# A change to a kernel

A Trainium2 kernel in raw Bass. Each change is traced through the code before it is run; then its result is given, and at the end why.

## The inputs

The reference program's inputs, by name, type and shape:

~~~text
x: float32 [32, 64, 512]
ctx_4096: float32 [32, 64, 512]
L0_xattn_Wq: float32 [64, 64]
L0_xattn_bq: float32 [64]
L0_xattn_Wk: float32 [64, 64]
L0_xattn_bk: float32 [64]
L0_xattn_Wv: float32 [64, 64]
L0_xattn_bv: float32 [64]
L0_xattn_Wo: float32 [64, 64]
L0_xattn_bo: float32 [64]
L0_ffn_w_gate: float32 [1376, 512]
L0_ffn_w_up: float32 [1376, 512]
L0_ffn_w_down: float32 [512, 1376]
L0_ffn_s_gate: float32 [1]
L0_ffn_s_up: float32 [1]
L0_ffn_s_down: float32 [1]
L1_xattn_Wq: float32 [512, 64]
L1_xattn_Wk: float32 [512, 64]
L1_xattn_Wv: float32 [512, 64]
L1_xattn_Wo: float32 [64, 512]
L1_xattn_bo: float32 [64]
L1_xattn_g: float32 [1, 64, 1]
L1_ffn_W: float32 [512, 512]
L1_ffn_b: float32 [512]
L1_ffn_A: float32 [512, 32]
L1_ffn_Bmat: float32 [32, 512]
L1_ffn_LiMEs: float32 [8, 32]
~~~

## The kernel

This version passes the check below. Parts that the changes do not touch are left out, as marked.

~~~python
import math
from contextlib import ExitStack
import concourse.bass as bass
from concourse import mybir
from concourse.alu_op_type import AluOpType as ALU
F32, F16, BF16 = mybir.dt.float32, mybir.dt.float16, mybir.dt.bfloat16
ACT = mybir.ActivationFunctionType
X = mybir.AxisListType.X
P = 128
D = 64
L = 512
HEADS = L // D
NC = L // P
BATCHES = 32
TILES = BATCHES * D // P
HALF = (slice(0, D), slice(D, P))
# ... lines 17 to 24 left out
LN_SCALE = 24
CTX0 = 80 * (TILES // 2)
def chunk(ap, c, n=P):
    return ap[:, c * n:(c + 1) * n]
def exists(i, n):
    return not isinstance(i, int) or 0 <= i < n
def wait(eng, sem, value):
    if not isinstance(value, int) or value > 0:
        eng.wait_ge(sem, value)
# ... lines 34 to 53 left out
class Scope:
    def __init__(self, nc, ctx, tag):
        self.nc, self.ctx, self.tag = nc, ctx, tag
    def sb(self, name, shape, dt=F32):
        return self.ctx.enter_context(self.nc.sbuf_tensor(f"{self.tag}_{name}", shape, dt))
    def ps(self, name, shape, dt=F32):
        return self.ctx.enter_context(self.nc.psum_tensor(f"{self.tag}_{name}", shape, dt))
# ... lines 61 to 73 left out
def row_rstd(k, n, start):
    r = k.rs
    def on_vector(dve):
        start(dve)
        dve.tensor_scalar(r.v[:, :], k.mv[:, :, 1], EPS, None, ALU.add).then_inc(r.v_ok, 1)
        dve.wait_ge(r.y_ok, n + 1)
# ... lines 80 to 87 left out
    def on_scalar(act):
        act.wait_ge(r.v_ok, n + 1)
        act.activation(r.ln[:, :], r.v[:, :], ACT.Ln).then_inc(r.ln_ok, 1)
        act.wait_ge(r.ln_ok, n + 1)
        act.activation(r.y[:, :], r.ln[:, :], ACT.Exp, scale=-0.5).then_inc(r.y_ok, 1)
    return on_vector, on_scalar
def setup(nc, a, k):
    with ExitStack() as ctx:
# ... lines 96 to 101 left out
        psW = s.ps("psW", [P, 512])
# ... lines 103 to 123 left out
        def _(act):
            act.dma_start(brow[0:1, 0, :], a["bq0"].unsqueeze(0)).then_inc(k.b_in, 16)
            act.dma_start(brow[0:1, 1, :], a["bk0"].unsqueeze(0)).then_inc(k.b_in, 16)
            for n, w in enumerate((a["Wq0"], a["Wk0"], a["Wv0"], a["Wo0"])):
                for h in range(2):
                    act.dma_start(w_two[HALF[h], n, :], w).then_inc(w_in, 16)
            for h in range(2):
                act.dma_start(k.bv2[HALF[h], :], a["bv0"].unsqueeze(1)).then_inc(w_in, 16)
                act.dma_start(k.bo2[HALF[h], :], a["bo0"].unsqueeze(1)).then_inc(w_in, 16)
# ... lines 133 to 135 left out
            for h in range(2):
                act.activation(k.wT0[HALF[h], :, h * D:(h + 1) * D],
                               psW[0:D, :].rearrange("p (n m) -> p n m", n=4)[:, :, h * D:(h + 1) * D],
                               ACT.Copy).then_inc(wT_ok, 1)
# ... lines 140 to 154 left out
        def _(dve):
            consts = ((k.ones, 1.0), (k.ones32, 1.0), (k.bias_rows[0], 0.0), (k.bias_rows[1], 0.0),
                      (k.bias_rows[2], 0.0), (k.blk, 0.0), (k.m_round, ROUND), (k.m_minus, -ROUND),
                      (k.half_ln, 0.5 * LN_SCALE * math.log(2.0)))
# ... lines 159 to 161 left out
            for h in range(2):
                dve.memset(k.blk[HALF[h], h * D:(h + 1) * D], 1.0).then_inc(const_ok, 1)
            dve.wait_ge(ident_ok, 2)
            dve.tensor_copy(k.ident16[:, :], k.ident[:, :]).then_inc(const_ok, 1)
# ... lines 166 to 198 left out
        def _(pe):
            pe.wait_ge(ident_ok, 1)
            pe.wait_ge(w_in, 16 * 12)
            for n in range(4):
                mm = pe.transpose(chunk(psW, n)[0:D, :], w_two[:, n, :], k.ident[:, :])
            mm.then_inc(w_ps, 1)
def later_loads(nc, a, k):
    late = k.late
    loads = [(late.brow[0:1, :], a["b1"].unsqueeze(0))]
    for h in range(2):
        loads.append((k.bo1[HALF[h], :], a["bo1"].unsqueeze(1)))
        loads.append((k.g8[HALF[h], :], a["g1"].rearrange("a d b -> (a d) b")))
# ... lines 211 to 262 left out
def later_weights(s, k, ps):
# ... lines 264 to 268 left out
    def on_scalar(act):
        for n, w in enumerate((k.wq_hi, k.wk_hi)):
            act.wait_ge(tr, 2 + n)
            act.activation(w[:, :], ps[n][:, :], ACT.Copy).then_inc(out1, 1)
        act.activation(k.A_hi[:, :, :], late.A4[:, :, :], ACT.Copy, scale=W_SCALE).then_inc(out1, 1)
        for i in range(NC):
            act.wait_ge(tr, 5 + i)
            act.activation(k.WT_hi[:, i, :], ps[WT_BANK[i]][:, :], ACT.Copy, scale=W_SCALE).then_inc(out1, 1)
    def on_vector(dve):
        dve.wait_ge(tr, 1)
        dve.tensor_copy(late.wo1T[:, :, :], ps[6][:, 0:NC * D].rearrange("p (n m) -> p n m", n=NC)).then_inc(out0, 1)
        for n, (hi, lo) in enumerate(((k.wq_hi, k.wq_lo), (k.wk_hi, k.wk_lo))):
            dve.wait_ge(out1, n + 1)
            dve.tensor_tensor(lo[:, :], ps[n][:, :], hi[:, :], ALU.subtract).then_inc(out0, 1)
        dve.wait_ge(tr, 4)
        for r in range(2):
            for b, rows in enumerate(HALF):
                dve.tensor_scalar(k.wv_wo[rows, r:HEADS:2, b * D:(b + 1) * D],
                                  ps[2 + r][0:D, :].rearrange("p (h m) -> p h m", h=HEADS)[:, r:HEADS:2, :],
# ... lines 288 to 291 left out
        for i in range(NC):
            dve.wait_ge(out1, 4 + i)
            dve.scalar_tensor_tensor(out=k.WT_lo[:, i, :], in0=ps[WT_BANK[i]][:, :], scalar=W_SCALE,
                                     in1=k.WT_hi[:, i, :], op0=ALU.mult, op1=ALU.subtract).then_inc(out0, 1)
    def on_tensor(pe):
        for c in range(NC):
            mm = pe.transpose(ps[6][:, c * D:(c + 1) * D], chunk(late.wo1, c), k.ident[0:D, 0:D])
        mm.then_inc(tr, 1)
        for n in range(2):
            for c in range(NC):
                mm = pe.transpose(chunk(ps[n], c), late.wdup[:, n, c, :], k.ident[:, :])
            mm.then_inc(tr, 1)
        pe.wait_ge(out0, 1)
        for h in range(HEADS):
            r = HALF[h % 2]
            mm = pe.matmul(ps[2 + h % 2][0:D, h * D:(h + 1) * D], late.wv1[r, h // 2, :], late.wo1T[r, h // 2, :],
                           start=True, stop=True)
        mm.then_inc(tr, 1)
        for i in range(NC):
            if i == 3:
                pe.wait_ge(out0, 2)
            for o in range(NC):
                mm = pe.transpose(chunk(ps[WT_BANK[i]], o), late.w_nat[:, o, i * P:(i + 1) * P], k.ident[:, :])
            mm.then_inc(tr, 1)
    return on_vector, on_scalar, on_tensor, out0, out1
def load_context0(sp, a, k, i, p):
# ... lines 318 to 320 left out
    for r in range(2):
        for b in range(2):
            sp.dma_start(k.ctx_h[p][HALF[r], b], par[i, r, :, b]).then_inc(k.ctx_in[p], 16)
def attention0(nc, a, k):
    with ExitStack() as ctx:
# ... lines 326 to 345 left out
        psQ, psK, psV, psS, psW, psO = (s.ps("ps" + n, [P, 512]) for n in "QKVSWO")
        (zero_ok, xn_ok, q_ps, k_ps, v_ps, s_ps, w_ps, o_ps, q_ok, k_ok, v_ok, mx_ok, sh_ok, ex_ok, sm_ok, rs_ok, pn_ok,
         wp_ok, x_ok, st_ok, mv_ok, ab_ok) = (s.sem(n) for n in (
             "zero_ok xn_ok q_ps k_ps v_ps s_ps w_ps o_ps q_ok k_ok v_ok mx_ok sh_ok ex_ok sm_ok rs_ok pn_ok "
# ... lines 350 to 402 left out
        def _(dve):
# ... lines 404 to 406 left out
            def step(i, p, j):
# ... lines 408 to 415 left out
                if exists(u, TILES):
                    dve.wait_ge(o_ps, u + 1)
# ... lines 418 to 425 left out
                if exists(i, TILES):
# ... lines 427 to 429 left out
                    for r in range(2):
                        dve.tensor_copy(k_t[HALF[r], :, :, r, :],
                                        psK[HALF[r], :].rearrange("p (c b e) -> p b c e", b=2, e=D)).then_inc(k_ok, 1)
# ... lines 433 to 442 left out
        def _(act):
# ... lines 444 to 450 left out
            def step(i, p, j, weights=False):
                t, u = i - 1, i - 2
                if exists(t, TILES):
                    act.wait_ge(sh_ok, t + 1)
                    wait(act, pn_ok, t)
                    act.activation(ex[:, :], sh[:, :], ACT.Exp, scale=D ** -0.5).then_inc(ex_ok, 1)
                weight_sum(i, 0, weights)
                if exists(i, TILES):
                    act.wait_ge(q_ps, i + 1)
                    act.activation(q_t[:, :], psQ[:, :], ACT.Copy).then_inc(q_ok, 1)
                    act.wait_ge(v_ps, i + 1)
                    act.wait_ge(zero_ok, 3)
                    for r in range(2):
                        act.activation(v_h[p][HALF[r], :, :, r, :],
                                       psV[HALF[r], :].rearrange("p (b c e) -> p b c e", b=2, e=D), ACT.Identity,
                                       bias=k.bv2[HALF[r], :]).then_inc(v_ok, 1)
                weight_sum(i, 1, weights)
                if exists(t, TILES):
                    act.wait_ge(w_ps, t + 1)
                    act.activation(wp[:, :], psW[:, :], ACT.Copy).then_inc(wp_ok, 1)
                weight_sum(i, 2, weights)
                if exists(u, TILES):
                    act.wait_ge(mv_ok, u + 2)
                    hold(act, ab_ok, u, k.passed)
                    act.activation(dump[:, :], k.x[:, u, :], ACT.Abs, scale=-1.0, bias=k.mv[:, u, 0:1],
# ... lines 476 to 488 left out
        def _(pe):
            def step(i, p, j):
                t = i - 1
                if exists(i, TILES):
# ... lines 493 to 495 left out
                    for c in range(NC):
                        mm = pe.matmul(chunk(psQ, c), chunk(xn[p], c), k.wT0[:, 0, :], start=False, stop=True,
                                       skip_group_check=True)
# ... lines 499 to 502 left out
                    for c in range(NC):
                        mm = pe.matmul(chunk(psK, c), chunk(ctx_n[p], c), k.wT0[:, 1, :], start=False,
                                       stop=True, skip_group_check=True)
# ... lines 506 to 509 left out
                if exists(t, TILES):
                    pe.wait_ge(pn_ok, t + 1)
                    for c in range(NC):
                        mm = pe.matmul(chunk(psW, c), chunk(pn, c), k.wT0[:, 3, :], start=True, stop=True)
                    mm.then_inc(w_ps, 1)
                if exists(i, TILES):
# ... lines 516 to 518 left out
                    for c in range(NC):
                        for b in range(2):
                            mm = pe.matmul(psS[HALF[b], c * P:(c + 1) * P], q_t[:, c * P + b * D:c * P + b * D + D],
                                           k_t[:, b, c, :, :], start=True, stop=True)
                    mm.then_inc(s_ps, 1)
                if exists(t, TILES):
# ... lines 525 to 527 left out
                    for c in range(NC):
                        for b in range(2):
                            mm = pe.matmul(psO[HALF[b], c * P:(c + 1) * P], wp[:, c * P + b * D:c * P + b * D + D],
                                           v_h[1 - p][:, b, c, :, :], start=True, stop=True)
                    mm.then_inc(o_ps, 1)
            sweep(pe, step, TILES, 1)
def ternary_weights(nc, a, k):
    with ExitStack() as ctx:
# ... lines 536 to 542 left out
        ps = [s.ps(f"ps{i}", [P, 512]) for i in range(8)]
        psT, psM = ps[0:6], ps[7]
# ... lines 545 to 547 left out
        vec_w, act_w, pe_w, out0, out1 = later_weights(s, k, ps)
# ... lines 549 to 577 left out
        def _(act):
# ... lines 579 to 581 left out
            for m in ON_ACT:
                n, w = pieces[m]
                act.activation(w, w, ACT.Identity, scale=inv[:, n:n + 1], bias=k.m_round[:, :]).then_inc(q1_act, 1)
# ... lines 585 to 654 left out
def feed_forward(nc, a, k):
    with ExitStack() as ctx:
# ... lines 657 to 674 left out
        psG = [s.ps(f"psG{i}", [P, 512]) for i in range(3)]
        psU = [s.ps(f"psU{i}", [P, 512]) for i in range(3)]
        psD = [s.ps(f"psD{p}", [P, 512]) for p in range(2)]
        (y_ok, yr_ok, xq_ok, g_ps, u_ps, r1_ok, r2_ok, h_ok, gm_ok, gd_ok, gi_ok, qs_ok, os_ok, hr_ok, hq_ok, pad_ok, d_ps, x_ok,
         st_ok, mv_ok) = (s.sem(n) for n in (
             "y_ok yr_ok xq_ok g_ps u_ps r1_ok r2_ok h_ok gm_ok gd_ok gi_ok qs_ok os_ok hr_ok hq_ok pad_ok d_ps x_ok "
# ... lines 681 to 710 left out
        def _(dve):
            def quantise(i):
                wait(dve, yr_ok, i)
                dve.tensor_scalar(y, k.x[:, i, :], k.mv[:, i, 0:1], k.s4[:, i:i + 1], ALU.subtract,
                                  ALU.mult).then_inc(y_ok, 1)
                dve.wait_ge(y_ok, i + 1)
# ... lines 717 to 721 left out
            def result(u):
                dve.wait_ge(d_ps, u + 1)
                dve.scalar_tensor_tensor(out=k.x[:, u, :], in0=psD[u % 2][:, :], scalar=os_[u % 4][:, :], in1=k.x[:, u, :],
                                         op0=ALU.mult, op1=ALU.add).then_inc(x_ok, 1)
# ... lines 726 to 754 left out
            for i in range(TILES + 3):
                u = i - 3
                for n in range(NB):
# ... lines 758 to 761 left out
                    if n == 0 and 0 <= u:
                        result(u)
# ... lines 764 to 768 left out
        def _(act):
            def gate(i, n):
                w = FFB[n][1] - FFB[n][0]
                act.wait_ge(g_ps, NB * i + n + 1)
                act.activation(r1[n][:, 0:w], psG[n][:, 0:w], ACT.Relu, scale=k.sg[:, i:i + 1]).then_inc(r1_ok, 1)
# ... lines 774 to 815 left out
def key_side(nc, a, k):
    with ExitStack() as ctx:
# ... lines 818 to 828 left out
        psK = [s.ps(f"psK{i}", [P, 2, 512]) for i in range(2)]
        psT = [s.ps(f"psT{b}", [P, 512]) for b in range(2)]
        psG = s.ps("psG", [P, 512])
        psM = s.ps("psM", [P, 512])
# ... lines 833 to 850 left out
        def _(dve):
# ... lines 852 to 867 left out
            def matrix(t):
                dve.wait_ge(rl_ok, t + 1)
                dve.wait_ge(m_ps, t + 1)
                dve.tensor_tensor(k.M[:, 2 * t:2 * t + 2, :, :], psM[:, :].rearrange("p (c b d) -> p b c d", b=2, d=D),
# ... lines 872 to 891 left out
        def _(act):
            def transposed(t):
                act.wait_ge(c_ps, t + 1)
                wait(act, g_ps, NC * (t - 1))
                act.activation(cT[t % 2][:, :, :].rearrange("p a b -> p (a b)"), psM[:, :], ACT.Copy).then_inc(cT_ok, 1)
# ... lines 897 to 907 left out
            for t in range(TILES + 1):
                for c in range(NC):
                    if t < TILES and c < NC - 1:
                        act.wait_ge(t_ps, 2 * NC * t + 2 * c + 1)
                        wait(act, g_ps, NC * (t - 1) + c + 1)
                        act.activation(eT[0][:, c, :], psT[0][:, :], ACT.Copy).then_inc(eT_act, 1)
                    if t + 1 + (c + 1) // NC < TILES:
                        exponentials(t + 1 + (c + 1) // NC, (c + 1) % NC)
                    if c == 0 and t > 0:
                        act.wait_ge(g_ps, NC * t)
                        wait(act, m_ps, t - 1)
                        act.activation(gT[:, :], psG[:, :], ACT.Copy).then_inc(gT_ok, 1)
                    if c == 1 and t + 1 < TILES:
                        transposed(t + 1)
        @block.tensor
        def _(pe):
            def context(t):
                pe.wait_ge(lo_ok, t + 1)
                wait(pe, M_ok, t - 2)
                for c in range(NC):
                    mm = pe.transpose(chunk(psM, c), chunk(cf[t % 2], c), k.ident[:, :])
                mm.then_inc(c_ps, 1)
            def keys(t, c):
                pe.wait_ge(lo_ok, t + 1)
                wait(pe, ek_ok, 2 * NC * t + 2 * c - 2)
                products = ((k.wk_hi, cs_hi[t % 2]), (k.wk_hi, cs_lo[t % 2]), (k.wk_lo, cs_hi[t % 2]))
                for n, (w, x) in enumerate(products):
                    for b in range(2):
                        mm = pe.matmul(psK[c % 2][:, b, :], w[HALF[b], c * P:(c + 1) * P], x[HALF[b], :],
                                       start=n == 0, stop=n == 2)
                mm.then_inc(k_ps, 1)
            def turn(t, j, b):
                pe.wait_ge(ek_ok, 2 * NC * t + 2 * NC)
                if b == 0 and j > 0:
                    pe.wait_ge(eT_act, (NC - 1) * t + j)
                else:
                    wait(pe, eT_dve, 5 * t - 1 if b == 0 else 5 * t + j)
                for c in range(NC):
                    mm = pe.transpose(chunk(psT[b], c), chunk(ek[t % 2][b][:, c, :], j), k.ident[:, :])
                mm.then_inc(t_ps, 1)
            def gather(t, j):
                if j == 0:
                    pe.wait_ge(cT_ok, t + 1)
                    wait(pe, gT_ok, t)
                if j < NC - 1:
                    pe.wait_ge(eT_act, (NC - 1) * t + j + 1)
                pe.wait_ge(eT_dve, 5 * t + j + 1 + j // (NC - 1))
                for b in range(2):
                    mm = pe.matmul(psG[HALF[b], :], cT[t % 2][:, j, b * D:(b + 1) * D], eT[b][:, j, :], start=j == 0,
                                   stop=j == NC - 1)
                mm.then_inc(g_ps, 1)
            def matrix(t):
                pe.wait_ge(gT_ok, t + 1)
                pe.wait_ge(cT_ok, min(t + 3, TILES))
                wait(pe, M_ok, t)
                for n in range(HEADS):
                    mm = pe.matmul(chunk(psM, n // 2)[HALF[n % 2], :], gT[:, n * D:(n + 1) * D], k.wv_wo[:, n, :],
                                   start=True, stop=True)
                mm.then_inc(m_ps, 1)
            for c in range(NC + 1):
                keys(c // NC, c % NC)
                if c == 0:
                    context(0)
            for t in range(TILES + 1):
                for c in range(NC):
                    if t + 1 + (c + 1) // NC < TILES:
                        keys(t + 1 + (c + 1) // NC, (c + 1) % NC)
                    if t < TILES:
                        turn(t, c, 0)
                        turn(t, c, 1)
                    if c > 0 and t < TILES:
                        gather(t, c - 1)
                    if c == 0 and t > 0:
                        gather(t - 1, NC - 1)
                    if c == 1 and t + 1 < TILES:
                        context(t + 1)
                    if c == 2 and t > 0:
                        matrix(t - 1)
def query_side(nc, a, k):
    with ExitStack() as ctx:
        s = Scope(nc, ctx, "query")
        gbo = s.sb("gbo", [P, 1])
        nmean = s.sb("nmean", [P, TILES])
        xn = s.sb("xn", [P, L])
        xs_hi = [s.sb(f"xs_hi{p}", [P, L], F16) for p in range(2)]
        xs_lo = [s.sb(f"xs_lo{p}", [P, L], F16) for p in range(2)]
        mq = [s.sb(f"mq{p}", [P, 2, 32], BF16) for p in range(2)]
        mT = [s.sb(f"mT{p}", [D, P], BF16) for p in range(2)]
        eq = [s.sb(f"eq{i}", [P, 2 * HEADS, D]) for i in range(3)]
# ... lines 997 to 1003 stand in the diff
        inv = s.sb("inv", [P, L])
        z = s.sb("z", [P, L])
# ... lines 1006 to 1012 stand in the diff
             "init_ok xn_ok hi_ok lo_ok q_ps mq_ok r_ps mT_ok f_ps eq_ok lq_ok rq_ok qn_ok x_ps qT_ok o_ps "
             "y_ok sq_ok ss_ps ln_ok inv_ok z_ok x_ok st_ok mv_ok").split())
        vec_x, act_x = row_rstd(k, 2, lambda e: None)
        block = s.block()
        SLOTS = TILES * NC
        LAST = SLOTS + 8
        def is_slot(g):
            return 0 <= g < SLOTS
        def is_tile(t):
            return 0 <= t < TILES
        @block.vector
        def _(dve):
            def low(t):
                dve.wait_ge(hi_ok, t + 1)
                wait(dve, q_ps, NC * (t - 1))
                dve.tensor_tensor(xs_lo[t % 2][:, :], xn[:, :], xs_hi[t % 2][:, :], ALU.subtract).then_inc(lo_ok, 1)
            def queries_max(g):
                dve.wait_ge(q_ps, g + 1)
                wait(dve, r_ps, g - 1)
                dve.tensor_reduce(mq[g % 2][:, :, 0:HEADS], psQ[g % 2][:, :, :].rearrange("p b (h d) -> p b h d", d=D), X,
                                  ALU.max, negate=True).then_inc(mq_ok, 1)
            def sums(g):
                dve.wait_ge(eq_ok, g + 1)
                wait(dve, rq_ok, g)
                dve.tensor_reduce(lq[:, :], eq[g % 3][:, :, :], X, ALU.add).then_inc(lq_ok, 1)
                dve.wait_ge(lq_ok, g + 1)
                wait(dve, qn_ok, g - 1)
                dve.reciprocal(rq[g % 2][:, :], lq[:, :]).then_inc(rq_ok, 1)
            def normalised(u):
                dve.wait_ge(inv_ok, u + 1)
                wait(dve, x_ok, u)
                dve.scalar_tensor_tensor(out=z[:, :], in0=inv[:, :], scalar=1e12, in1=y[:, :], op0=ALU.min,
                                         op1=ALU.mult).then_inc(z_ok, 1)
            def stats(u):
                dve.wait_ge(x_ok, u + 1)
                wait(dve, mv_ok, u)
                dve.bn_stats(six[:, :], k.x[:, u, :]).then_inc(st_ok, 1)
                dve.wait_ge(st_ok, u + 1)
                dve.bn_aggr(k.mv[:, u, :], six[:, :]).then_inc(mv_ok, 1)
            for p in range(2):
                dve.memset(mq[p][:, :, :], 0.0).then_inc(init_ok, 1)
            dve.tensor_scalar(nmean[:, :], k.mv[:, :, 0], -1.0, None, ALU.mult).then_inc(init_ok, 1)
            dve.tensor_tensor(gbo[:, :], k.g8[:, :], k.bo1[:, :], ALU.mult).then_inc(init_ok, 1)
            dve.wait_ge(init_ok, 4)
            vec_x(dve)
            low(0)
            for g in range(LAST):
                t, c = g // NC, g % NC
                if is_slot(g):
                    queries_max(g)
                if c == 1 and is_tile(t - 3):
                    stats(t - 3)
                if c == 2 and is_tile(t + 1):
                    low(t + 1)
                if c == 3 and is_tile(t - 2):
                    normalised(t - 2)
                if is_slot(g - 1):
                    sums(g - 1)
            stats(TILES - 1)
        @block.gpsimd
        def _(pool):
            def normed(t):
                wait(pool, lo_ok, t)
                wait(pool, hi_ok, t)
                pool.tensor_scalar(xn[:, :], k.x[:, t, :], nmean[:, t:t + 1], k.rstd[:, t:t + 1], ALU.add,
                                   ALU.mult).then_inc(xn_ok, 1)
            def high(t):
                pool.wait_ge(xn_ok, t + 1)
                wait(pool, q_ps, NC * (t - 1))
                pool.tensor_scalar(xs_hi[t % 2][:, :], xn[:, :], 1.0, 0.0, ALU.mult, ALU.add).then_inc(hi_ok, 1)
            pool.wait_ge(k.rs.rstd_ok, 3)
            normed(0)
            high(0)
            for g in range(LAST):
                t, c = g // NC, g % NC
                if c == 0 and is_tile(t + 1):
                    normed(t + 1)
                if c == 1 and is_tile(t + 1):
                    high(t + 1)
                if c == 3 and is_tile(t - 2):
                    u = t - 2
                    pool.wait_ge(z_ok, u + 1)
                    pool.tensor_tensor(k.x[:, u, :], k.x[:, u, :], z[:, :], ALU.add).then_inc(x_ok, 1)
                if is_slot(g - 1):
                    m = g - 1
                    pool.wait_ge(rq_ok, m + 1)
                    wait(pool, x_ps, m - 1)
                    pool.tensor_tensor(qn[m % 2][:, :, :], eq[m % 3][:, :, :],
                                       rq[m % 2][:, :].unsqueeze(2).broadcast_to([P, 2 * HEADS, D]),
                                       ALU.mult).then_inc(qn_ok, 1)
        @block.scalar
        def _(act):
            def exponentials(g):
                act.wait_ge(f_ps, g + 1)
                wait(act, qn_ok, g - 2)
# ... lines 1108 to 1124 stand in the diff
                act.activation(sq[:, :], psF[:, :], ACT.Square, bias=k.bo1[:, :]).then_inc(sq_ok, 1)
# ... lines 1126 to 1132 stand in the diff
                act.activation(inv[:, :], ln[:, :], ACT.Exp, scale=-0.5, bias=k.half_ln[:, :]).then_inc(inv_ok, 1)
            act.wait_ge(init_ok, 4)
            act_x(act)
            for g in range(LAST):
# ... lines 1137 to 1153 stand in the diff
                t, c = g // NC, g % NC
                pe.wait_ge(lo_ok, t + 1)
                wait(pe, eq_ok, g - 1)
                products = ((xs_hi[t % 2], k.wq_hi), (xs_lo[t % 2], k.wq_hi), (xs_hi[t % 2], k.wq_lo))
                for n, (x, w) in enumerate(products):
                    for b in range(2):
                        mm = pe.matmul(psQ[g % 2][:, b, :], x[HALF[b], c * P:(c + 1) * P], w[HALF[b], :], start=n == 0,
                                       stop=n == 2, skip_group_check=True)
                mm.then_inc(q_ps, 1)
# ... lines 1163 to 1169 stand in the diff
                    rows = slice(32 * b, 32 * b + 32)
                    mm = pe.matmul(psQ[g % 2][:, b, :], mT[g % 2][rows, :], k.ind[rows, :], start=False, stop=True,
                                   skip_group_check=True)
                mm.then_inc(f_ps, 1)
            def turn(g):
                pe.wait_ge(qn_ok, g + 1)
                wait(pe, qT_ok, g)
                for b in range(2):
                    for j in range(NC):
                        mm = pe.transpose(psX[:, b, j * P:(j + 1) * P],
# ... lines 1180 to 1212 stand in the diff
    with ExitStack() as ctx:
        s = Scope(nc, ctx, "proj")
        x_s = [s.sb(f"x_s{p}", [P, L]) for p in range(2)]
        x_hi = [s.sb(f"x_hi{p}", [P, NC, P], F16) for p in range(2)]
        x_lo = [s.sb(f"x_lo{p}", [P, NC, P], F16) for p in range(2)]
        psT = [s.ps(f"psT{i}", [P, 512]) for i in range(2)]
        psH = [s.ps(f"psH{i}", [P, 512]) for i in range(2)]
        psZ = [s.ps(f"psZ{i}", [P, 512]) for i in range(2)]
        t_ps, xs_ok, xhi_ok, xlo_ok, z_ps, z_ok, h_ps, hs_ok, x_ok = (s.sem(n) for n in (
            "t_ps xs_ok xhi_ok xlo_ok z_ps z_ok h_ps hs_ok x_ok").split())
        vec_x, act_x = row_rstd(k, 3, lambda e: None)
        block = s.block()
        @block.scalar
        def _(act):
            def high(i, p):
                act.wait_ge(t_ps, i + 1)
                wait(act, h_ps, i - 1)
                act.activation(x_hi[p][:, :, :].rearrange("p a b -> p (a b)"), psT[p][:, :], ACT.Copy).then_inc(xhi_ok, 1)
            def step(i, p, j):
                if exists(i + 1, TILES):
                    high(i + 1, 1 - p)
                hold(act, z_ps, i + 1, k.passed)
                act.activation(k.zT[:, i, :], psZ[p][:, 0:P], ACT.Copy, scale=1.0 / W_SCALE).then_inc(z_ok, 1)
            act_x(act)
            high(0, 0)
            sweep(act, step, TILES, 0)
        @block.vector
        def _(dve):
            def normed(i, p):
                wait(dve, t_ps, i - 1)
                dve.tensor_scalar(x_s[p][:, :], k.x[:, i, :], k.mv[:, i, 0:1], k.rstd[:, bass.ds(i, 1)], ALU.subtract,
                                  ALU.mult).then_inc(xs_ok, 1)
            def low(i, p):
                dve.wait_ge(xhi_ok, i + 1)
                dve.tensor_tensor(x_lo[p][:, :, :].rearrange("p a b -> p (a b)"), psT[p][:, :],
                                  x_hi[p][:, :, :].rearrange("p a b -> p (a b)"), ALU.subtract).then_inc(xlo_ok, 1)
            def step(i, p, j):
                if exists(i + 1, TILES):
                    low(i + 1, 1 - p)
                if exists(i + 2, TILES):
                    normed(i + 2, p)
                dve.wait_ge(h_ps, i + 1)
                dve.tensor_scalar(k.Hs[:, i, :], psH[p][:, 0:EXPERTS], 1.0 / W_SCALE, None, ALU.mult).then_inc(hs_ok, 1)
                dve.scalar_tensor_tensor(out=k.x[:, i, :], in0=psH[p][:, :], scalar=1.0 / W_SCALE, in1=k.x[:, i, :],
                                         op0=ALU.mult, op1=ALU.add).then_inc(x_ok, 1)
            vec_x(dve)
            normed(0, 0)
            normed(1, 1)
            low(0, 0)
            sweep(dve, step, TILES, 0)
        @block.tensor
        def _(pe):
            def up(i, p):
                pe.wait_ge(xs_ok, i + 1)
                wait(pe, xlo_ok, i - 1)
                for c in range(NC):
                    mm = pe.transpose(chunk(psT[p], c), chunk(x_s[p], c), k.ident[:, :])
                mm.then_inc(t_ps, 1)
            def step(i, p, j):
                if exists(i + 1, TILES):
                    up(i + 1, 1 - p)
                pe.wait_ge(xlo_ok, i + 1)
                wait(pe, z_ok, i - 1)
                parts = ((k.A_hi, x_hi[p]), (k.A_lo, x_hi[p]), (k.A_hi, x_lo[p]))
                for m, (w, xT) in enumerate(parts):
                    for c in range(NC):
                        mm = pe.matmul(psZ[p][:, 0:P], w[:, c, :], xT[:, c, :], start=m == 0 and c == 0,
                                       stop=m == 2 and c == NC - 1)
                mm.then_inc(z_ps, 1)
                wait(pe, x_ok, i - 1)
                pe.matmul(psH[p][:, :], k.ones[:, :], k.bias_rows[2][:, :], start=True, stop=False)
                parts = ((x_hi[p], k.WT_hi), (x_hi[p], k.WT_lo), (x_lo[p], k.WT_hi))
                for m, (xT, w) in enumerate(parts):
                    for c in range(NC):
                        mm = pe.matmul(psH[p][:, :], xT[:, c, :], w[:, c, :], start=False,
                                       stop=m == 2 and c == NC - 1)
                mm.then_inc(h_ps, 1)
            up(0, 0)
            sweep(pe, step, TILES, 0)
def experts(nc, a, k):
    TE = [P, TILES, EXPERTS]
    with ExitStack() as ctx:
# ... lines 1295 to 1307 left out
        psA = s.ps("psA", [P, 512])
        psB = s.ps("psB", [P, 512])
        psP = s.ps("psP", [P, 4, 512])
        psD = [psA, psB, s.ps("psD2", [P, 512]), s.ps("psD3", [P, 512])]
# ... lines 1312 to 1392 left out
        def _(act):
# ... lines 1394 to 1396 left out
            act.activation(w[:, :, :], u[:, :, :], ACT.Exp, scale=-2.0).then_inc(act_ok, 1)
            for q in range(4):
                act.wait_ge(zp_ok, q + 1)
                act.activation(zs[:, :].rearrange("p (g q n) -> p q g n", q=4, n=P)[:, q],
                               zp[:, :].rearrange("p (g q n) -> p q g n", q=4, n=P)[:, q], ACT.Copy).then_inc(zs_ok, 1)
# ... lines 1402 to 1408 left out
        def _(pe):
# ... lines 1410 to 1418 left out
            for q in range(4):
                mm = pe.transpose(chunk(psB, q), wf[:, 4 * q:4 * q + 4, :].rearrange("p a b -> p (a b)"), k.ident[:, :])
# ... lines 1421 to 1429 left out
            for n, t in enumerate(order):
# ... lines 1431 to 1433 left out
                pe.matmul(psD[n % 4][:, :], chunk(zs, t), k.bm_parts[:, :], start=True, stop=True).then_inc(d_ps, 1)
def program(nc, a):
    with ExitStack() as ctx:
# ... lines 1437 to 1442 left out
        k.rs.v, k.rs.ln, k.rs.y, k.rs.t = (s.sb("rs_" + n, [P, TILES]) for n in ("v", "ln", "y", "t"))
        k.rs.v_ok, k.rs.ln_ok, k.rs.y_ok, k.rs.t_ok, k.rs.rstd_ok = (
            s.sem("rs_" + n) for n in ("v_ok", "ln_ok", "y_ok", "t_ok", "rstd_ok"))
# ... lines 1446 to 1448 left out
        k.ident16 = s.sb("ident16", [P, P], BF16)
# ... lines 1450 to 1453 left out
        k.blk = s.sb("blk", [P, P])
# ... lines 1455 to 1500 left out
        with ExitStack() as ctx_c:
            c = Scope(nc, ctx_c, "all")
            k.M = c.sb("M", [P, BATCHES, NC, D])
# ... lines 1504 to 1529 left out
~~~

## The check

Each version is built for the chip and then run in the instruction-level simulator with its race detector on. The run must end, and the outputs must be finite and agree with the reference within bounds. A version can fail by a data race, a semaphore race, a deadlock, NaN or inf, wrong values, a read of memory that it has not written, or a refusal by the build. The simulator fills memory that was never written with NaN and refuses most reads of bytes that still belong to an earlier tile.

## Change 1, to the kernel above

~~~diff
--- before.py
+++ after.py
@@ -997,7 +997,7 @@
         lq = s.sb("lq", [P, 2 * HEADS])
         rq = [s.sb(f"rq{p}", [P, 2 * HEADS]) for p in range(2)]
         qn = [s.sb(f"qn{p}", [P, 2 * HEADS, D]) for p in range(2)]
-        qT = [s.sb(f"qT{p}", [P, 2 * NC, L]) for p in range(2)]
+        qT = [s.sb(f"qT{p}", [P, 2 * NC, P]) for p in range(2)]
         y = s.sb("y", [P, L])
         sq = s.sb("sq", [P, L])
         ln = s.sb("ln", [P, L])
@@ -1006,7 +1006,8 @@
         six = s.sb("six", [P, 6])
         psQ = [s.ps(f"psQ{i}", [P, 2, 512]) for i in range(2)]
         psX = s.ps("psX", [P, 2, 512])
-        psR = s.ps("psR", [D, P], BF16)
+        psN = s.ps("psN", [P, 512])
+        psR = psN[0:D, 0:D].bitcast(BF16)
         psF = s.ps("psF", [P, 512])
         (init_ok, xn_ok, hi_ok, lo_ok, q_ps, mq_ok, r_ps, mT_ok, f_ps, eq_ok, lq_ok, rq_ok, qn_ok, x_ps, qT_ok, o_ps,
          y_ok, sq_ok, ss_ps, ln_ok, inv_ok, z_ok, x_ok, st_ok, mv_ok) = (s.sem(n) for n in (
@@ -1108,17 +1109,16 @@
                 act.activation(eq[g % 3][:, :, :].rearrange("p h d -> p (h d)"), psQ[g % 2][:, :, :].rearrange("p b n -> p (b n)"),
                                ACT.Exp).then_inc(eq_ok, 1)
             def transposed(g):
-                t, c = g // NC, g % NC
                 act.wait_ge(x_ps, g + 1)
-                wait(act, o_ps, t - 1)
-                act.activation(qT[t % 2][:, :, c * P:(c + 1) * P], psX[:, :, :].rearrange("p b (j n) -> p (b j) n", n=P),
+                wait(act, o_ps, g - 1)
+                act.activation(qT[g % 2][:, :, :].rearrange("p j n -> p (j n)"), psX[:, :, :].rearrange("p b n -> p (b n)"),
                                ACT.Copy).then_inc(qT_ok, 1)
             def shift(g):
                 act.wait_ge(r_ps, g + 1)
                 wait(act, f_ps, g - 1)
-                act.activation(mT[g % 2][:, :], psR[:, :], ACT.Copy).then_inc(mT_ok, 1)
+                act.activation(mT[g % 2][:, :], psR, ACT.Copy).then_inc(mT_ok, 1)
             def result(u):
-                act.wait_ge(o_ps, u + 1)
+                act.wait_ge(o_ps, NC * u + NC)
                 wait(act, z_ok, u)
                 act.activation(y[:, :], psF[:, :], ACT.Identity, scale=k.g8[:, :], bias=gbo[:, :]).then_inc(y_ok, 1)
                 wait(act, ss_ps, u)
@@ -1126,7 +1126,7 @@
             def norm_ln(u):
                 act.wait_ge(ss_ps, u + 1)
                 wait(act, inv_ok, u)
-                act.activation(ln[:, :], psF[:, :], ACT.Ln, scale=2.0 ** LN_SCALE).then_inc(ln_ok, 1)
+                act.activation(ln[:, :], psN[:, :], ACT.Ln, scale=2.0 ** LN_SCALE).then_inc(ln_ok, 1)
             def norm_inv(u):
                 act.wait_ge(ln_ok, u + 1)
                 wait(act, z_ok, u)
@@ -1137,17 +1137,16 @@
                 t, c = g // NC, g % NC
                 if is_slot(g - 1):
                     exponentials(g - 1)
+                if is_tile(t - 2) and c == 0:
+                    result(t - 2)
+                if is_tile(t - 2) and c == 1:
+                    norm_ln(t - 2)
                 if is_slot(g - 3):
                     transposed(g - 3)
                 if is_slot(g):
                     shift(g)
-                if is_tile(t - 2):
-                    if c == 0:
-                        result(t - 2)
-                    if c == 1:
-                        norm_ln(t - 2)
-                    if c == 2:
-                        norm_inv(t - 2)
+                if is_tile(t - 2) and c == 2:
+                    norm_inv(t - 2)
         @block.tensor
         def _(pe):
             def queries(g):
@@ -1163,7 +1162,8 @@
             def shift(g):
                 pe.wait_ge(mq_ok, g + 1)
                 wait(pe, mT_ok, g)
-                pe.transpose(psR[:, :], mq[g % 2][:, :, :].rearrange("p b n -> p (b n)"), k.ident16[:, :]).then_inc(r_ps, 1)
+                wait(pe, ln_ok, g // NC - 1)
+                pe.transpose(psR, mq[g % 2][:, :, :].rearrange("p b n -> p (b n)"), k.ident16[:, :]).then_inc(r_ps, 1)
             def fold(g):
                 pe.wait_ge(mT_ok, g + 1)
                 for b in range(2):
@@ -1180,33 +1180,30 @@
                                           qn[g % 2][:, b * HEADS + 2 * j:b * HEADS + 2 * j + 2, :].rearrange("p h d -> p (h d)"),
                                           k.ident[:, :])
                 mm.then_inc(x_ps, 1)
-            def out(t, j):
-                if j == 0:
-                    pe.wait_ge(qT_ok, NC * t + NC)
-                    wait(pe, ln_ok, t)
-                for b in range(2):
-                    mm = pe.matmul(psF[HALF[b], :], k.M[:, 2 * t + b, j, :], qT[t % 2][:, b * NC + j, :], start=j == 0,
-                                   stop=j == NC - 1)
-                if j == NC - 1:
-                    mm.then_inc(o_ps, 1)
+            def out(g):
+                t, c = g // NC, g % NC
+                pe.wait_ge(qT_ok, g + 1)
+                wait(pe, y_ok, t)
+                wait(pe, sq_ok, t)
+                for j in range(NC):
+                    for b in range(2):
+                        mm = pe.matmul(chunk(psF, c)[HALF[b], :], k.M[:, 2 * t + b, j, :], qT[g % 2][:, b * NC + j, :],
+                                       start=j == 0, stop=j == NC - 1, skip_group_check=True)
+                mm.then_inc(o_ps, 1)
             for g in range(LAST):
                 t, c = g // NC, g % NC
                 if is_slot(g):
                     queries(g)
                 if is_slot(g - 1):
                     fold(g - 1)
+                if c == 1 and is_tile(t - 2):
+                    pe.wait_ge(sq_ok, t - 1)
+                    wait(pe, mT_ok, min(g, SLOTS))
+                    pe.matmul(psN[:, :], k.blk[:, :], sq[:, :], start=True, stop=True).then_inc(ss_ps, 1)
                 if is_slot(g - 3):
                     turn(g - 3)
-                if c == 3 and is_tile(t - 1):
-                    out(t - 1, 0)
-                    out(t - 1, 1)
-                if c == 0 and is_tile(t - 2):
-                    out(t - 2, 2)
-                    out(t - 2, 3)
-                if c == 1 and is_tile(t - 2):
-                    pe.wait_ge(sq_ok, t - 1)
-                    pe.wait_ge(y_ok, t - 1)
-                    pe.matmul(psF[:, :], k.blk[:, :], sq[:, :], start=True, stop=True).then_inc(ss_ps, 1)
+                if is_slot(g - 4):
+                    out(g - 4)
                 if is_slot(g):
                     shift(g)
 def projection(nc, a, k):
~~~

### Trace

1. The diff, hunk by hunk.
 - qT shrinks from [P, 8, 512] to [P, 8, 128], two buffers.
 - psR's own bank goes. psN [P, 512] appears, and psR becomes a BF16 view of psN[0:64, 0:64].
 - ACT `transposed` writes qT[g % 2] whole and waits o_ps at g - 1. ACT `shift` takes psR as an AP. `result` waits o_ps at NC*u + NC.
 - `norm_ln` reads psN instead of psF.
 - The ACT loop moves `result` and `norm_ln` ahead of `transposed` and `shift`. `norm_inv` stays last.
 - PE `shift` gains `wait(pe, ln_ok, g // NC - 1)`.
 - PE `out(g)` works per slot into chunk(psF, c), waiting qT_ok, y_ok and sq_ok. The norm matmul goes to psN and moves ahead of `turn`, with a new mT_ok wait. `out(g - 4)` precedes `shift(g)`.

2. Space and shapes. PSUM before: psQ 2 x 2 banks, psX 2, psR 1, psF 1, which is 8. After: 4 + 2 + 1 (psN) + 1 (psF) = 8, so it fits. SBUF falls: each qT goes from 16 KiB to 4 KiB per partition. The view psN[0:64, 0:64] holds 64 fp32 columns, or 128 BF16 elements, giving [64, 128]. That matches the transpose of mq viewed as [128, 64]. It starts on a word and has an even run, which the Trainium skill's PSUM page requires for 2-byte transposes to land in place. The transposed copy is [P, 1024] on both sides. In `out`, the stationary operand is [128, 64] and the moving one [128, 128], into 64 partitions by 128 columns, so the shapes agree.

3. qT ring. `transposed(g)` writes qT[g % 2]; the last reader is out(g - 2), whose increment makes o_ps = g - 1. For g = 2 the wait is o_ps >= 1, and out(0) gives it. On PE, out(0) sits in slot 4, while ACT's transposed(2) sits in slot 5. Going the other way, out(0) needs qT_ok >= 1, from ACT slot 3. No cycle, and the reuse is guarded.

4. psX. turn(g) still waits qT_ok >= g, given by transposed(g - 1) in ACT slot g + 2, while turn(g) is in PE slot g + 3. That closes it.

5. Accumulation in psF. Each slot opens a group per half with start at j == 0. This clears written-bits over the whole bank in that half's quadrants, other chunks included. Is a partial sum lost? Groups b = 0 and b = 1 use different quadrants, and all four j of one chunk finish before the next chunk starts. Earlier chunks are complete and only their bits are cleared, not their data. No loss.

6. psF against its readers. `result(0)` is in ACT slot 8 and waits o_ps >= 4. out(3) is issued in PE slot 7, so it is available. out(4) is in PE slot 8 with t = 1 and waits y_ok >= 1 and sq_ok >= 1, both from result(0). ACT reaches result(0) after exponentials(7), whose f_ps >= 8 comes from fold(7), which PE issues in slot 8 before out(4). So out(4) can proceed and does not overlap the reads.

7. psN as the norm bank. In PE slot 9 (t = 2, c = 1) the matmul is guarded by `pe.wait_ge(sq_ok, t - 1)`, which is 1, and `wait(pe, mT_ok, min(g, SLOTS))`, which is 9. mT_ok = 9 means ACT has copied shifts 0 to 8 out of psR. The bank would be free of ACT reads, provided PE reaches this point.

8. The new wait in PE `shift`: which slot first makes it positive, and who meets it? NC = 512 // 128 = 4. For g = 0 to 3 the value is -1, for g = 4 to 7 it is 0, and the helper emits nothing for either. For g = 8 it is 8 // 4 - 1 = 1, so PE waits ln_ok >= 1 before the transpose of slot 8.

9. Who increments ln_ok? Only `norm_ln(u)`, by `act.activation(ln[:, :], psN[:, :], ACT.Ln, ...).then_inc(ln_ok, 1)`. The first call is under `is_tile(t - 2) and c == 1`, so t = 2, c = 1, which is ACT slot 9. It begins with `act.wait_ge(ss_ps, u + 1)`, that is ss_ps >= 1.

10. Who increments ss_ps? The PE matmul into psN under `c == 1 and is_tile(t - 2)`, first at g = 9. In PE's program order, slot 8 is queries(8), fold(7), turn(5), out(4), shift(8); only then comes slot 9 with queries(9), fold(8) and the psN matmul. PE therefore stands at the wait in shift(8) for an increment that depends on a matmul later in its own stream. The skill's reorder window pulls only LDWEIGHTS ahead; matmuls stay in program order, so nothing rescues it.

11. Does ACT reach slot 9 independently? In slot 8 its `shift(8)` has `act.wait_ge(r_ps, g + 1)`, 9, met only by PE's transpose of slot 8. That has not been issued, so ACT stops too, one slot before norm_ln(0). DVE's queries_max(9) then waits q_ps >= 10, which never comes, and Pool runs dry behind it. Here the wait belongs to tile u = t - 2, whose norm is taken at c == 1, but the condition already applies at c == 0.

12. Remaining places. The later PE waits y_ok and sq_ok at t are of the right tile. `result(15)` in slot 68 needs o_ps >= 64, and out(63) is in slot 67. norm_inv in slot 10 follows norm_ln. Neither these nor steps 2 to 7 show a race or an illegal operand earlier than slot 8.

13. Weighing. The cycle is PE shift(8) waiting for ln_ok 1, which waits for ss_ps 1, which waits for PE slot 9. It holds on every schedule, with no timing involved. No build refusal appears in the printed lines. The forecast is a hang in query_side at slot 8.

Verdict before the run: it deadlocks (chance of passing: 3 in 100).

### Result

The version deadlocked.

~~~text
DeadlockException: Deadlock detected!
simulate(): machine quiescent with 7 timeline(s) still parked — deadlock:
  Core 0: ACT waits for PE, PE waits for ACT.
  The program has branches, so an instruction said to be still to come may never run.
  Core 0: ACT is stuck at I-7657 (EventSemaphore, just before kernel.py:1119): query_r_ps (Sem212) is 8 and must be >= 9. PE I-8563 (Matmult, kernel.py:1166) would add 1, but PE is stuck at it; 55 more instructions would add to it.
  Core 0: PE is stuck at I-8563 (Matmult, kernel.py:1166): query_ln_ok (Sem225) is 0 and must be >= 1. ACT I-7663 (Activation, kernel.py:1129) would add 1, but comes 4 instructions after I-7657, where ACT is stuck; 15 more instructions would add to it.
  Core 0: DVE is stuck at I-6605 (EventSemaphore, just before kernel.py:1033): query_q_ps (Sem210) is 9 and must be >= 10. PE I-8571 (Matmult, kernel.py:1159) would add 1, but comes 7 instructions after I-8563, where PE is stuck; 54 more instructions would add to it.
  Core 0: PL is stuck at I-7316 (EventSemaphore, just before kernel.py:1101): query_rq_ok (Sem217) is 8 and must be >= 9. DVE I-6612 (Reciprocal, kernel.py:1041) would add 1, but comes 5 instructions after I-6605, where DVE is stuck; 55 more instructions would add to it.
  Core 0: SP is stuck at I-10680 (EventSemaphore): barrier_Pool_Activation_PE_DVE_SP_release (Sem97) is 0 and must be >= 1. PL I-10683 (EventSemaphore) would add 4, but comes 179 instructions after I-7316, where PL is stuck; 2 more instructions would add to it.
~~~

## Trying a fix

Step 10 of the trace found this cycle: query_ln_ok is 0 and must be >= 1 at I-8563, the transpose of shift(8), so ACT waits for query_r_ps 9. The wait must first ask for 1 at g = 9, behind the psN matmul: (g - 1) // NC - 1.

~~~diff
--- before.py
+++ after.py
@@ -1163,5 +1163,5 @@
                 pe.wait_ge(mq_ok, g + 1)
                 wait(pe, mT_ok, g)
-                wait(pe, ln_ok, g // NC - 1)
+                wait(pe, ln_ok, (g - 1) // NC - 1)
                 pe.transpose(psR, mq[g % 2][:, :, :].rearrange("p b n -> p (b n)"), k.ident16[:, :]).then_inc(r_ps, 1)
             def fold(g):
~~~

For g = 8 the count is 0, so the transpose runs and mT_ok reaches 9. In slot 9 the psN matmul precedes shift(9), which waits ln_ok >= 1, so norm_ln(0) reads first. Slots 10 to 12 keep 1 and slot 13 asks for 2. In slots 65 and 69 no shift remains, but sq_ok through z_ok and inv_ok orders the earlier ln read. The remaining risk is a fault hidden beyond slot 8, likely small. Chance of passing: 91 in 100.

The patched version passed the check.

The run confirms that the deadlock is gone and that the outputs agree; the patched version was not run on a chip. The patch cures the fault. It delays only the request for each count by one slot, to where the norm matmul already stands ahead of `shift`, and gives up no part of the change. No other printed wait needs the same mend. No run tested the other hunks singly.

## Why change 1 failed

The rule is program order in the code: a wait must not need an increment that depends on a later instruction of the same stream. The Trainium skill's TensorE page keeps matmuls in program order and pulls only LDWEIGHTS ahead.

Before the change, `psR` had its own bank and the transpose waited for no `ln_ok`. That wait stood in `out`, two slots behind the norm matmul it depended on. A chip would hang too (not run).

The trace in hindsight. The forecast was right, by the right cause. Steps 8 to 10 decided it, and they hold; step 11 also gave the stops of ACT and DVE as the message does. The pass of the patched version settles, for the simulator, the doubts closed in steps 3 to 7 and 12: the `qT` ring, `psX` reuse, the groups in `psF`, the shared bank `psN` and the last tile's `result(15)` in slot 68.

To carry over. When two users come to share one PSUM bank in a software pipeline, find the first slot where each new wait turns positive and check that its increment does not depend on a later instruction of the waiting engine's own stream.
